# A change to a kernel

A Trainium2 kernel in raw Bass. Each change is traced through the code before it is run; then its result is given, and at the end why.

## The inputs

From the reference program:

~~~python
kernel_name = 'mk_rec_standalone_d1_rec_r8_ecd686'
_drawn_inputs = setup_inputs
def setup_inputs(seed: int=0):
    np.random.seed(seed)
    _w = jnp.asarray
    def _rec_inputs():
        import jax
        import jax.numpy as jnp
        _rk = jax.random.key(seed)
        r_x = jax.random.randint(jax.random.fold_in(_rk, 1), (2500,), 0, 2500, jnp.int32)
        return r_x
    r_x = _rec_inputs()
    def _L0_rec_setup():
        import jax, jax.numpy as jnp
        import numpy as np
        N_NODES = 2500
        N_EDGES = 40000
        D_EMB = 1024
        N_HID = 1024
        N_CLASS = 40
        def _spmm(row, col, val, x):
            msg = val[:, None] * x[col]
            return jax.ops.segment_sum(msg, row, num_segments=N_NODES)
        def _ngcf_layer(row, col, val, x, W1, W2):
            support = _spmm(row, col, val, x)
            return support @ W1 + support * x @ W2
        key = jax.random.key(seed)
        ks = jax.random.split(key, 10)
        x = jnp.arange(N_NODES, dtype=jnp.int64)
        edge_row = jax.random.randint(ks[0], (N_EDGES,), 0, N_NODES, dtype=jnp.int32)
        edge_col = jax.random.randint(ks[1], (N_EDGES,), 0, N_NODES, dtype=jnp.int32)
        edge_val = jax.random.uniform(ks[2], (N_EDGES,), dtype=jnp.float32)
        emb = jax.random.normal(ks[3], (N_NODES, D_EMB), dtype=jnp.float32) * 0.02
        s1 = 1.0 / np.sqrt(D_EMB)
        s2 = 1.0 / np.sqrt(N_HID)
        W1a = jax.random.normal(ks[4], (D_EMB, N_HID), dtype=jnp.float32) * s1
        W2a = jax.random.normal(ks[5], (D_EMB, N_HID), dtype=jnp.float32) * s1
        W1h = jax.random.normal(ks[6], (D_EMB, N_HID), dtype=jnp.float32) * s1
        W2h = jax.random.normal(ks[7], (D_EMB, N_HID), dtype=jnp.float32) * s1
        W1o = jax.random.normal(ks[8], (N_HID, N_CLASS), dtype=jnp.float32) * s2
        W2o = jax.random.normal(ks[9], (N_HID, N_CLASS), dtype=jnp.float32) * s2
        return {'x': x, 'edge_row': edge_row, 'edge_col': edge_col, 'edge_val': edge_val, 'emb': emb, 'W1a': W1a, 'W2a': W2a, 'W1h': W1h, 'W2h': W2h, 'W1o': W1o, 'W2o': W2o}
    _L0_rec_all = _L0_rec_setup()
    _L0_rec_in = {k: v for k, v in _L0_rec_all.items() if k in ('edge_row', 'edge_col', 'edge_val', 'emb', 'W1a', 'W2a', 'W1h', 'W2h', 'W1o', 'W2o')}
    del _L0_rec_all
    return {'r_x': r_x, 'L0_rec_edge_row': _L0_rec_in['edge_row'], 'L0_rec_edge_col': _L0_rec_in['edge_col'], 'L0_rec_edge_val': _L0_rec_in['edge_val'], 'L0_rec_emb': _L0_rec_in['emb'], 'L0_rec_W1a': _L0_rec_in['W1a'], 'L0_rec_W2a': _L0_rec_in['W2a'], 'L0_rec_W1h': _L0_rec_in['W1h'], 'L0_rec_W2h': _L0_rec_in['W2h'], 'L0_rec_W1o': _L0_rec_in['W1o'], 'L0_rec_W2o': _L0_rec_in['W2o']}
def setup_inputs(seed=0):
    import zlib
    import numpy as np
    out = dict(_drawn_inputs(seed))
    spreads = {}
    factors = {'L0_rec_edge_val': 4.305,
     'L0_rec_emb': 3.361,
     'L0_rec_W1h': 3.345,
     'L0_rec_W2h': 8.0,
     'L0_rec_W2o': 8.0}
    for name, (base, spread) in spreads.items():
        noise = np.random.default_rng([zlib.crc32(name.encode()), seed]).standard_normal(out[name].shape)
        drawn = base * np.exp(spread * noise) if base else spread * noise
        out[name] = jnp.asarray(drawn.astype(out[name].dtype))
    for name, factor in factors.items():
        out[name] = (out[name] * factor).astype(out[name].dtype)
    return out
~~~

## The kernel

This version passes the check below. Lines that stand in the diff are not repeated here, as marked.

~~~python
from contextlib import ExitStack
import concourse.bass as bass
from concourse import mybir
DT = mybir.dt
F32, F32R, I32, BF16, F16 = DT.float32, DT.float32r, DT.int32, DT.bfloat16, DT.float16
ALU = mybir.AluOpType
ACT = mybir.ActivationFunctionType
AXIS = mybir.AxisListType
P = 128
N_NODES, N_EDGES, D, N_CLASS = 2500, 40000, 1024, 40
M = 125
BINS = N_NODES // M
EP = 125
EJ = N_EDGES // EP
TILE = 128
PAIR = 2 * TILE
PAIRS = (N_EDGES + BINS * (PAIR - 1)) // PAIR
PAIRS += PAIRS % 2
TILES = 2 * PAIRS
RING = 4
# ... lines 21 to 27 stand in the diff
    h2 = nc.dram_tensor("h2", (N_NODES, D), F32, kind="Internal").ap()
    sources = [emb, h2]
    source_blocks = [t.rearrange("(b p) d -> b p d", p=M) for t in sources]
    h2_blocks = source_blocks[1]
    with ExitStack() as ctx:
        def sb(name, shape, dt):
            return ctx.enter_context(nc.sbuf_tensor(name, shape, dt))
        def sem(name):
            return ctx.enter_context(nc.semaphore(name))
# ... lines 37 to 91 stand in the diff
        LAYERS = (0, 1)
        def both(name):
            return [sem(f"{name}{layer}") for layer in LAYERS]
        row_in = [[sem(f"row_in{layer}_{s}") for s in range(RING)] for layer in LAYERS]
        idx_copied, pairs_asked, gathered = both("idx_copied"), both("pairs_asked"), both("gathered")
# ... lines 97 to 104 stand in the diff
        def bin_bounds(eng, b):
            first = eng.value_load(table[0:1, bass.ds(STARTS + b, 1)], min_val=0, max_val=MAX_PAIR)
            extra = eng.value_load(table[0:1, bass.ds(EXTRAS + b, 1)], min_val=0, max_val=MAX_PAIR)
            return first, extra
# ... lines 109 to 119 stand in the diff
            sp.dma_start(e_row_i, edge_row.rearrange("(p j) -> p j", p=EP)).then_inc(edges_in, 16)
            sp.dma_start(e_col_i, edge_col.rearrange("(p j) -> p j", p=EP)).then_inc(edges_in, 16)
            sp.dma_start(e_val, edge_val.rearrange("(p j) -> p j", p=EP)).then_inc(edges_in, 16)
            for q in range(2 * KC):
                if q >= RING:
                    sp.wait_ge(w_lo_ready, q - RING + 1)
                w = (w1h, w2h)[q // KC]
                c = q % KC
                sp.dma_start(raw[:, q % RING, :], w[c * P:(c + 1) * P, :]).then_inc(w_in[q % RING], 16)
            sp.wait_ge(slots_ready, 1)
            sp.dma_start(w_out[:, 0], w1o.rearrange("(c p) k -> p c k", p=P)).then_inc(w_out_in, 16)
            sp.dma_start(w_out[:, 1], w2o.rearrange("(c p) k -> p c k", p=P)).then_inc(w_out_in, 16)
            total = total_pairs(sp)
            for layer in LAYERS:
                with sp.Fori(0, total, 2) as i:
                    for s in range(RING):
                        sp.wait_ge(row_in[layer][s], i * 8 + 16)
                        sp.sem_inc(gathered[layer], 1)
            sp.wait_ge(result_ready, 1)
            sp.dma_start(out.rearrange("(b p) k -> p b k", p=M), logits).then_inc(stored, 16)
            sp.wait_ge(stored, 16)
        @block_ctx.gpsimd
# ... lines 142 to 148 stand in the diff
            nc.gpsimd.memset(ones[:], 1.0).then_inc(consts_ready, 1)
            pool.wait_ge(consts_ready, 4)
            nc.gpsimd.affine_select(out=lower[:], in_=ones[:], compare_op=ALU.is_gt, fill=0.0, base=0,
                                    pattern=[[1, P]], channel_multiplier=-1).then_inc(consts_ready, 1)
            nc.gpsimd.affine_select(out=ident[:], in_=ones[:], compare_op=ALU.is_equal, fill=0.0, base=0,
                                    pattern=[[1, P]], channel_multiplier=-1).then_inc(consts_ready, 1)
            for q in range(2 * KC):
                pool.wait_ge(w_hi_ready, q + 1)
                nc.gpsimd.tensor_tensor(w_lo[:, q, :], raw[:, q % RING, :], w_hi[:, q, :].bitcast(F32),
                                        ALU.subtract).then_inc(w_lo_ready, 1)
            pool.wait_ge(slots_ready, 1)
            total = total_pairs(pool)
            for layer in LAYERS:
                if layer == 1:
                    pool.wait_ge(h2_stored, 16 * BINS)
                source = sources[layer]
                def gather_pair(i, h, free):
                    if free:
                        pool.wait_ge(msg_lo_ready[layer], i * 2 - 2)
                    nc.gpsimd.tensor_copy(gather_idx[:, 2 * h:2 * h + 2],
                                          slot_col[:, bass.ds(i * 2, 2)]).then_inc(idx_copied[layer], 1)
                    pool.wait_ge(idx_copied[layer], i + 1)
                    pool.sem_inc(pairs_asked[layer], 1)
                    for s in (2 * h, 2 * h + 1):
                        nc.gpsimd.indirect_dma_start(
                            out=raw[:, s, :], out_offset=None, in_=source,
                            in_offset=bass.IndirectOffsetOnAxis(ap=gather_idx[:, s:s + 1], axis=0),
                        ).then_inc(row_in[layer][s], 16)
                for h in range(2):
                    gather_pair(h, h, False)
                with pool.Fori(2, total, 2) as i:
                    i = i.with_bounds(min_val=2, max_val=PAIRS - 2)
                    for h in range(2):
                        gather_pair(i + h, h, True)
        @block_ctx.scalar
        def _(act):
            nc.scalar.preload_act_table_set("natural_log_exp_and_others")
            for q in range(2 * KC):
                act.wait_ge(w_in[q % RING], 16 * (q // RING + 1))
                nc.scalar.activation(w_hi[:, q, :], raw[:, q % RING, :], ACT.Copy).then_inc(w_hi_ready, 1)
            act.wait_ge(slots_ready, 1)
            for layer in LAYERS:
                def load_block(w):
                    act.dma_start(block, source_blocks[layer][bass.ds(w, 1)].rearrange("o p d -> (o p) d")
                                  ).then_inc(block_in[layer], 16)
                def pair(i):
                    slot = act.snap((i & 1) * 2)
                    for s in range(2):
                        act.wait_ge(gathered[layer], i * 2 + s + 1)
                        act.wait_ge(slot_free[layer], i * 2 + s + 1)
                        nc.scalar.activation(msg_hi[:, bass.ds(slot + s, 1), :].rearrange("p o d -> p (o d)"),
# ... lines 200 to 215 stand in the diff
                        nc.scalar.activation(h_out, ps[0:M, OUT_BANK:OUT_BANK + 2, :].rearrange("p n d -> p (n d)"),
                                             ACT.Relu).then_inc(out_ready[layer], 1)
                    else:
                        nc.scalar.activation(logits[:, bass.ds(w, 1), :].rearrange("p o k -> p (o k)"),
                                             ps[0:M, OUT_BANK, 0:N_CLASS], ACT.Copy).then_inc(out_ready[layer], 1)
                def store(w):
                    if layer == 0:
# ... lines 223 to 252 stand in the diff
                    act.wait_ge(h2_stored, 16 * BINS)
                load_block(0)
                step(0, 0, multiplies=False)
                step(1, 1)
                with act.Fori(2, BINS, 2) as b:
                    b = b.with_bounds(min_val=2, max_val=BINS - 2)
                    step(b, 0)
                    step(b + 1, 1)
                step(BINS, 0, sums=False)
                finish(BINS - 1)
                store(BINS - 1)
            act.wait_ge(soft_step, 2)
            nc.scalar.activation(exps, logits, ACT.Exp).then_inc(exp_ready, 1)
            act.wait_ge(soft_step, 3)
            nc.scalar.activation(stat[0:M, 1, :], stat[0:M, 0, :], ACT.Ln).then_inc(ln_ready, 1)
        @block_ctx.vector
        def _(dve):
            steps = [0]
            def then(ins):
                steps[0] += 1
                ins.then_inc(dve_step, 1)
                dve.wait_ge(dve_step, steps[0])
# ... lines 275 to 286 stand in the diff
            for b in range(2, BINS):
                then(nc.vector.scalar_tensor_tensor(out=e_bin, in0=e_rowf, scalar=float(M * b), in1=e_bin,
                                                    op0=ALU.is_ge, op1=ALU.add))
            then(nc.vector.scalar_tensor_tensor(out=e_rloc, in0=e_bin, scalar=-float(M), in1=e_rowf,
                                                op0=ALU.mult, op1=ALU.add))
            then(nc.vector.memset(e_rank, 0.0))
            count = bin_stat[0:EP, 0, :]
            dve.wait_ge(consts_ready, 6)
            ones_row = ones[0:EP, 0:1].broadcast_to([EP, EJ])
            for b in range(BINS):
                then(nc.vector.tensor_scalar(e_ind, e_bin, float(b), None, ALU.is_equal))
                then(nc.vector.tensor_tensor_scan(e_scan, ones_row, e_ind, 0.0, ALU.mult, ALU.add))
# ... lines 299 to 305 stand in the diff
            pairs, incl, first, last = (bin_stat[:, k, :] for k in range(1, 5))
            off = bin_stat[0:EP, 5, :]
            then(nc.vector.tensor_scalar(bin_int[:], totals, float(PAIR - 1), None, ALU.add))
            then(nc.vector.tensor_scalar(bin_int[:], bin_int[:], 8, None, ALU.logical_shift_right))
            then(nc.vector.tensor_scalar(pairs, bin_int[:], 1.0, None, ALU.max))
            then(nc.vector.tensor_tensor_scan(incl, ones[:, 0:1].broadcast_to([P, BINS]), pairs, 0.0, ALU.mult, ALU.add))
            then(nc.vector.tensor_tensor(first, incl, pairs, ALU.subtract))
            then(nc.vector.tensor_scalar(bin_int[:, 0:1], incl[:, BINS - 1:BINS], 1.0, None, ALU.add))
            then(nc.vector.tensor_scalar(bin_int[:, 0:1], bin_int[:, 0:1], 1, 1, ALU.logical_shift_right, ALU.logical_shift_left))
            then(nc.vector.tensor_copy(incl[:, BINS - 1:BINS], bin_int[:, 0:1]))
            then(nc.vector.tensor_tensor(last, incl, first, ALU.subtract))
            nc.vector.tensor_copy(table[:, STARTS:STARTS + BINS], first)
            nc.vector.tensor_copy(table[:, STARTS + BINS:STARTS + BINS + 1], incl[:, BINS - 1:BINS])
            then(nc.vector.tensor_scalar(table[:, EXTRAS:EXTRAS + BINS], last, -1.0, None, ALU.add))
            then(nc.vector.scalar_tensor_tensor(out=off, in0=first[0:EP], scalar=float(PAIR), in1=base,
                                                op0=ALU.mult, op1=ALU.add))
            then(nc.vector.tensor_scalar(off, off, -1.0, None, ALU.add))
            for b in range(BINS):
                then(nc.vector.tensor_scalar(e_tmp, e_bin, float(b), off[:, b:b + 1], ALU.is_equal, ALU.mult))
                then(nc.vector.tensor_tensor(e_rank, e_rank, e_tmp, ALU.add))
            then(nc.vector.tensor_copy(e_pos_i, e_rank))
            then(nc.vector.tensor_scalar(e_tmp_i, e_pos_i, 7, None, ALU.logical_shift_right))
# ... lines 328 to 356 stand in the diff
                    for s in range(2):
                        dve.wait_ge(msg_hi_ready[layer], i * 2 + s + 1)
                        nc.vector.scalar_tensor_tensor(
                            out=msg_lo[:, bass.ds(slot + s, 1), :].rearrange("p o d -> p (o d)"),
                            in0=raw[:, bass.ds(slot + s, 1), :].rearrange("p o d -> p (o d)"),
                            scalar=slot_val[:, bass.ds(i * 2 + s, 1)],
                            in1=msg_hi[:, bass.ds(slot + s, 1), :].rearrange("p o d -> p (o d)").bitcast(F32),
                            op0=ALU.mult, op1=ALU.subtract).then_inc(msg_lo_ready[layer], 1)
                    for s in range(2):
# ... lines 366 to 393 stand in the diff
                step(0, 0, multiplies=False)
                step(1, 1)
                with dve.Fori(2, BINS, 2) as b:
                    b = b.with_bounds(min_val=2, max_val=BINS - 2)
                    step(b, 0)
                    step(b + 1, 1)
                step(BINS, 0, sums=False)
            dve.wait_ge(out_ready[1], BINS)
            maxima = stat[0:M, 0, :]
            nc.vector.tensor_reduce(maxima, logits, AXIS.X, ALU.max).then_inc(soft_step, 1)
            dve.wait_ge(soft_step, 1)
            nc.vector.tensor_tensor(logits, logits, maxima.unsqueeze(2).broadcast_to([M, BINS, N_CLASS]),
                                    ALU.subtract).then_inc(soft_step, 1)
            dve.wait_ge(exp_ready, 1)
            nc.vector.tensor_reduce(maxima, exps, AXIS.X, ALU.add).then_inc(soft_step, 1)
            dve.wait_ge(ln_ready, 1)
            nc.vector.tensor_tensor(logits, logits, stat[0:M, 1, :].unsqueeze(2).broadcast_to([M, BINS, N_CLASS]),
                                    ALU.subtract).then_inc(result_ready, 1)
        @block_ctx.tensor
        def _(pe):
            pe.wait_ge(consts_ready, 6)
            pe.wait_ge(counts_ready, 1)
# ... lines 416 to 433 stand in the diff
                    slot = pe.snap((i & 1) * 2)
                    for s in range(2):
                        pe.wait_ge(msg_lo_ready[layer], i * 2 + s + 1)
                        pe.wait_ge(row_hot_ready[layer], i * 2 + s + 1)
                        for part in (msg_hi, msg_lo):
                            for n in range(2):
                                last = nc.tensor.matmul(
                                    ps[:, SUM_BANK[parity] + n, :], row_hot[:, s, :],
# ... lines 442 to 491 stand in the diff
                    pe.wait_ge(w_out_in, 32)
                step(0, 0, multiplies=False)
                step(1, 1)
                with pe.Fori(2, BINS, 2) as b:
                    b = b.with_bounds(min_val=2, max_val=BINS - 2)
                    step(b, 0)
                    step(b + 1, 1)
                step(BINS, 0, sums=False)
_INS = ["L0_rec_edge_row", "L0_rec_edge_col", "L0_rec_edge_val", "L0_rec_emb",
        "L0_rec_W1h", "L0_rec_W2h", "L0_rec_W1o", "L0_rec_W2o"]
def kernel(**inputs):
    import numpy as np
    import concourse.bacc as bacc
    from concourse.bass_utils import run_bass_kernel_spmd
    nc = bacc.Bacc("TRN2", target_bir_lowering=False, num_devices=1)
    arrays, args = {}, []
    for name in _INS:
        a = np.ascontiguousarray(inputs[name])
        arrays[f"in_{name}"] = a
        args.append(nc.dram_tensor(f"in_{name}", a.shape, mybir.dt.from_np(a.dtype), kind="ExternalInput").ap())
    out = nc.dram_tensor("out", (N_NODES, N_CLASS), F32, kind="ExternalOutput").ap()
    ngcf_kernel(nc, *args, out)
    return run_bass_kernel_spmd(nc, [arrays], core_ids=[0]).results[0]["out"]
~~~

## The check

Each version is built for the chip and then run in the instruction-level simulator with its race detector on. The run must end, and the outputs must be finite and agree with the reference within bounds. A version can fail by a data race, a semaphore race, a deadlock, NaN or inf, wrong values, a read of memory that it has not written, or a refusal by the build. The simulator fills memory that was never written with NaN and refuses most reads of bytes that still belong to an earlier tile.

## Change 1, to the kernel above

~~~diff
--- before.py
+++ after.py
@@ -21,7 +21,12 @@
 KC = D // P
 HALF = 512
 N_FIELDS = 5
+GROUP = 8
 COL_MID = N_NODES // 2
+UNITS = (KC, KC // 2)
+TURN = ({0: [0, 1], 1: [2], 2: [3], 3: [4], 4: [5], 5: [6], 6: [7]}, {0: [0, 1], 3: [2], 4: [3]})
+CONVERT = ({0: [0, 1], 2: [2], 3: [3], 4: [4], 5: [5], 6: [6], 7: [7]}, {2: [0], 3: [1], 6: [2], 7: [3]})
+MULTIPLY = ({1: [0], 2: [1], 3: [2], 4: [3], 5: [4], 6: [5], 7: [6, 7]}, {4: [0], 5: [1], 7: [2, 3]})
 STARTS, EXTRAS = 0, 32
 MAX_PAIR = PAIRS - 1
 def ngcf_kernel(nc, edge_row, edge_col, edge_val, emb, w1h, w2h, w1o, w2o, out):
@@ -37,55 +42,55 @@
         w_hi = sb("w_hi", [P, 2 * KC, D], F32R)
         w_lo = sb("w_lo", [P, 2 * KC, D], F32R)
         raw = sb("raw", [P, RING, D], F32)
+        slot_val = sb("slot_val", [P, TILES], F32)
+        slot_row = sb("slot_row", [P, TILES], F32)
+        slot_col = sb("slot_col", [P, TILES], I32)
+        gather_idx = sb("gather_idx", [P, RING], I32)
+        iota_row = sb("iota_row", [P, P], F32)
+        ident = sb("ident", [P, P], F32)
+        table = sb("table", [P, 64], I32)
+        with ExitStack() as binning:
+            def bin_sb(name, shape, dt):
+                return binning.enter_context(nc.sbuf_tensor(name, shape, dt))
+            edge = bin_sb("edge", [P, 8, EJ], F32)
+            edge_16 = bin_sb("edge_16", [P, N_FIELDS + 1, EJ], F16)
+            hot_hi = bin_sb("hot_hi", [P, 2, GROUP, TILES], F16)
+            hot_place = bin_sb("hot_place", [P, P, GROUP], F16)
+            hot_lo = bin_sb("hot_lo", [P, 2, N_FIELDS, P, GROUP], F16)
+            iota_place = bin_sb("iota_place", [P, P, GROUP], F16)
+            iota_hi = bin_sb("iota_hi", [P, TILES], F16)
+            lower = bin_sb("lower", [P, P], F32)
+            ones = bin_sb("ones", [P, P], F32)
+            bin_stat = bin_sb("bin_stat", [P, 6, BINS], F32)
+            bin_int = bin_sb("bin_int", [P, BINS], I32)
+        e_row_i, e_col_i = edge[0:EP, 0].bitcast(I32), edge[0:EP, 1].bitcast(I32)
+        e_pos_i, e_tmp_i = e_row_i, e_col_i
+        e_val, e_rowf, e_bin, e_ind, e_scan, e_tmp = (edge[0:EP, n] for n in range(2, 8))
+        e_rank, e_hi = e_rowf, e_ind
+        fields_bf, fields_f16 = edge_16[0:EP, 0:3].bitcast(BF16), edge_16[0:EP, 3:5]
+        e_rloc, e_colc, e_lo = (edge_16[0:EP, n] for n in range(3, 6))
         msg_hi = sb("msg_hi", [P, RING, D], F32R)
         msg_lo = sb("msg_lo", [P, RING, D], F32R)
         row_hot = sb("row_hot", [P, 2, P], F32R)
         conv_hi = sb("conv_hi", [P, 2, 2, P], F32R)
         conv_lo = sb("conv_lo", [P, 2, 2, P], F32R)
-        slots = sb("slots", [P, 3, TILES], F32)
-        slot_val, slot_row, slot_col = slots[:, 0, :], slots[:, 1, :], slots[:, 2, :].bitcast(I32)
-        hots_16 = slots[:, :, :].rearrange("p f t -> p (f t)").bitcast(F16)
-        hot_hi = hots_16[:, 0:2 * TILES].rearrange("p (s t) -> p s t", s=2)
-        hot_lo = hots_16[:, 2 * TILES:2 * TILES + 2 * N_FIELDS * P].rearrange(
-            "p (s f l) -> p s f l", s=2, f=N_FIELDS)
-        gather_idx = sb("gather_idx", [P, RING], I32)
-        iota_row = sb("iota_row", [P, P], F32)
-        iota_lo = sb("iota_lo", [P, P], F16)
-        iota_hi = sb("iota_hi", [P, TILES], F16)
-        ident = sb("ident", [P, P], F32)
-        lower = sb("lower", [P, P], F32)
-        ones = sb("ones", [P, P], F32)
-        table = sb("table", [P, 64], I32)
-        bin_stat = sb("bin_stat", [P, 8, BINS], F32)
-        bin_int = sb("bin_int", [P, BINS], I32)
+        support_sb = sb("support", [P, D], F32)
+        block_sb = sb("own_rows", [P, D], F32)
+        h_sb = sb("h_sb", [P, D], F32)
+        w_out = sb("w_out", [P, 2, KC, N_CLASS], F32)
+        logits_sb = sb("logits", [P, BINS, N_CLASS], F32)
         stat = sb("stat", [P, 2, BINS], F32)
-        region = sb("region", [P, 4608], F32)
-        def edge_array(n):
-            return region[0:EP, n * EJ:(n + 1) * EJ]
-        e_row_i, e_col_i = edge_array(0).bitcast(I32), edge_array(1).bitcast(I32)
-        e_pos_i, e_tmp_i = e_row_i, e_col_i
-        e_val, e_rowf, e_bin = edge_array(2), edge_array(3), edge_array(4)
-        e_rank = e_rowf
-        fields = [edge_array(7), edge_array(8), edge_array(9), edge_array(5), edge_array(6)]
-        v_hi, v_mid, v_lo, e_rloc, e_colc = fields
-        e_ind, e_scan, e_tmp = edge_array(10), edge_array(11), edge_array(12)
-        e_hi, e_lo = e_ind, e_scan
-        e_half = region[0:EP, 12 * EJ:12 * EJ + EJ // 2].bitcast(BF16)
-        support = region[0:M, 0:D]
-        block = region[0:M, D:2 * D]
-        h_out = region[0:M, 2 * D:3 * D]
-        conv_f32 = region[:, 2 * D:2 * D + 512].rearrange("p (r s m) -> p r s m", r=2, s=2)
-        w_out = region[:, 3 * D:3 * D + 2 * KC * N_CLASS].rearrange("p (w c k) -> p w c k", w=2, c=KC)
-        LOG0 = 3 * D + 2 * KC * N_CLASS
-        logits = region[0:M, LOG0:LOG0 + BINS * N_CLASS].rearrange("p (b k) -> p b k", b=BINS)
-        exps = region[0:M, 0:BINS * N_CLASS].rearrange("p (b k) -> p b k", b=BINS)
+        support, block, h_out = support_sb[0:M], block_sb[0:M], h_sb[0:M]
+        conv_f32 = h_sb[:, :].rearrange("p (r s m) -> p r s m", r=2, s=4)
+        logits = logits_sb[0:M]
+        exps = support_sb[0:M, 0:BINS * N_CLASS].rearrange("p (b k) -> p b k", b=BINS)
         ps = ctx.enter_context(nc.psum_tensor("ps", [P, 8, HALF], F32))
         BASE_BANK, FIELD_BANK = 0, 1
         SUM_BANK, OUT_BANK, T_BANK = (0, 2), 4, 6
         edges_in, consts_ready, counts_ready, base_ready = (
             sem("edges_in"), sem("consts_ready"), sem("counts_ready"), sem("base_ready"))
-        hot_ready, hot_used, slots_ready, table_ready = (
-            sem("hot_ready"), sem("hot_used"), sem("slots_ready"), sem("table_ready"))
+        place_ready, hot_ready, hot_used, slots_ready = (
+            sem("place_ready"), sem("hot_ready"), sem("hot_used"), sem("slots_ready"))
         w_in = [sem(f"w_in{s}") for s in range(RING)]
         w_hi_ready, w_lo_ready, w_out_in = sem("w_hi_ready"), sem("w_lo_ready"), sem("w_out_in")
         dve_step = sem("dve_step")
@@ -97,8 +102,8 @@
         msg_hi_ready, msg_lo_ready, row_hot_ready = both("msg_hi_ready"), both("msg_lo_ready"), both("row_hot_ready")
         slot_free = both("slot_free")
         block_in, support_ready, product_ready = both("block_in"), both("support_ready"), both("product_ready")
-        turned, conv_hi_ready, conv_lo_ready = both("turned"), both("conv_hi_ready"), both("conv_lo_ready")
-        chunk_done, out_ready = both("chunk_done"), both("out_ready")
+        turned, conv_hi_ready, conv_lo_ready = both("turned"), both("conv_hi_ready"), sem("conv_lo_ready")
+        unit_done, out_ready = both("unit_done"), both("out_ready")
         h2_stored = sem("h2_stored")
         soft_step, exp_ready, ln_ready, result_ready, stored = (
             sem("soft_step"), sem("exp_ready"), sem("ln_ready"), sem("result_ready"), sem("stored"))
@@ -109,11 +114,17 @@
         def total_pairs(eng):
             return eng.value_load(table[0:1, STARTS + BINS:STARTS + BINS + 1], min_val=2, max_val=PAIRS)
         def portion(eng, first, extra, c, pair):
-            lo = eng.snap(first + 1 + ((extra * c) >> 3))
-            hi = eng.snap(first + 1 + ((extra * (c + 1)) >> 3))
+            lo = eng.snap(first + 1 + ((extra * c + KC - 1) >> 3))
+            hi = eng.snap(first + 1 + ((extra * (c + 1) + KC - 1) >> 3))
             with eng.If(lo < hi):
                 with eng.Fori(lo, hi) as i:
                     pair(i.with_bounds(min_val=1, max_val=MAX_PAIR))
+        def unit_chunks(layer, u):
+            size = KC // UNITS[layer]
+            return range(u * size, (u + 1) * size)
+        def turned_unit(layer, u):
+            n = 2 * KC // UNITS[layer]
+            return ps[:, T_BANK + u % 2, 0:n * P].rearrange("p (s m) -> p s m", s=n)[:, :, 0:M]
         block_ctx = ctx.enter_context(nc.Block())
         @block_ctx.sync
         def _(sp):
@@ -142,7 +153,7 @@
         def _(pool):
             nc.gpsimd.iota(iota_row[:], pattern=[[1, P]], base=0, channel_multiplier=0,
                            allow_small_or_imprecise_dtypes=True).then_inc(consts_ready, 1)
-            nc.gpsimd.iota(iota_lo[:], pattern=[[1, P]], base=0, channel_multiplier=0,
+            nc.gpsimd.iota(iota_place[:], pattern=[[1, P], [0, GROUP]], base=0, channel_multiplier=0,
                            allow_small_or_imprecise_dtypes=True).then_inc(consts_ready, 1)
             nc.gpsimd.iota(iota_hi[:], pattern=[[1, TILES]], base=0, channel_multiplier=0,
                            allow_small_or_imprecise_dtypes=True).then_inc(consts_ready, 1)
@@ -200,16 +211,15 @@
                                              raw[:, bass.ds(slot + s, 1), :].rearrange("p o d -> p (o d)"),
                                              ACT.Copy, scale=slot_val[:, bass.ds(i * 2 + s, 1)],
                                              ).then_inc(msg_hi_ready[layer], 1)
-                def convert(w, c):
-                    q = w * KC + c
+                def convert(w, u):
+                    q = w * UNITS[layer] + u
                     act.wait_ge(turned[layer], q + 1)
                     if not isinstance(q, int) or q >= 2:
-                        act.wait_ge(chunk_done[layer], q - 1)
-                    turned_c = ps[:, T_BANK + c % 2, 0:2 * P].rearrange("p (s m) -> p s m", s=2)[:, :, 0:M]
-                    to = (conv_hi, conv_f32)[layer][:, c % 2, :, 0:M]
-                    nc.scalar.activation(to, turned_c, ACT.Copy).then_inc(conv_hi_ready[layer], 1)
+                        act.wait_ge(unit_done[layer], q - 1)
+                    nc.scalar.activation((conv_hi, conv_f32)[layer][:, u % 2, :, 0:M], turned_unit(layer, u),
+                                         ACT.Copy).then_inc(conv_hi_ready[layer], 1)
                 def finish(w):
-                    act.wait_ge(chunk_done[layer], w * KC + KC)
+                    act.wait_ge(unit_done[layer], (w + 1) * UNITS[layer])
                     if layer == 0:
                         if not isinstance(w, int) or w >= 1:
                             act.wait_ge(h2_stored, w * 16)
@@ -223,30 +233,32 @@
                         act.wait_ge(out_ready[layer], w + 1)
                         act.dma_start(h2_blocks[bass.ds(w, 1)].rearrange("o p d -> (o p) d"), h_out
                                       ).then_inc(h2_stored, 16)
+                def leave(b, parity, end, later):
+                    act.wait_ge(slot_free[layer], end * 2 + RING)
+                    if later:
+                        act.wait_ge(turned[layer], (b - 1) * UNITS[layer])
+                    nc.scalar.activation(
+                        support, ps[0:M, SUM_BANK[1 - parity]:SUM_BANK[1 - parity] + 2, :].rearrange("p n d -> p (n d)"),
+                        ACT.Copy).then_inc(support_ready[layer], 1)
                 def step(b, parity, sums=True, multiplies=True):
                     w = b - 1
                     later = not isinstance(b, int) or b >= 2
                     if sums:
                         first, extra = bin_bounds(act, b)
                         pair(first)
-                    if multiplies:
-                        end = first if sums else total_pairs(act)
-                        act.wait_ge(slot_free[layer], end * 2 + RING)
-                        if later:
-                            act.wait_ge(turned[layer], w * KC)
-                        nc.scalar.activation(
-                            support, ps[0:M, SUM_BANK[1 - parity]:SUM_BANK[1 - parity] + 2, :].rearrange("p n d -> p (n d)"),
-                            ACT.Copy).then_inc(support_ready[layer], 1)
-                        convert(w, 0)
-                        if later:
-                            finish(w - 1)
+                    end = first if sums else total_pairs(act)
                     for c in range(KC):
                         if sums:
                             portion(act, first, extra, c, pair)
-                        if multiplies and c < KC - 1:
-                            convert(w, c + 1)
-                        if multiplies and c == 0 and later:
-                            store(w - 1)
+                        if multiplies:
+                            if c == 0:
+                                leave(b, parity, end, later)
+                            for u in CONVERT[layer].get(c, []):
+                                convert(w, u)
+                            if c == 0 and later:
+                                finish(w - 1)
+                            if c == 1 and later:
+                                store(w - 1)
                     if multiplies and sums:
                         load_block(b)
                 if layer == 1:
@@ -275,12 +287,10 @@
             for layer in LAYERS:
                 dve.sem_inc(slot_free[layer], RING)
             dve.wait_ge(edges_in, 48)
-            rest = e_val
-            for part in (v_hi, v_mid, v_lo):
-                then(nc.vector.tensor_copy(e_half, rest))
-                then(nc.vector.tensor_copy(part, e_half))
-                if part is not v_lo:
-                    then(nc.vector.tensor_tensor(e_val, rest, part, ALU.subtract))
+            for k in range(3):
+                then(nc.vector.tensor_copy(fields_bf[:, k], e_val))
+                if k < 2:
+                    then(nc.vector.tensor_tensor(e_val, e_val, fields_bf[:, k], ALU.subtract))
             nc.vector.tensor_scalar(e_colc, e_col_i, -float(COL_MID), None, ALU.add)
             then(nc.vector.tensor_copy(e_rowf, e_row_i))
             then(nc.vector.tensor_scalar(e_bin, e_rowf, float(M), None, ALU.is_ge))
@@ -299,7 +309,7 @@
                 nc.vector.tensor_copy(count[:, b:b + 1], e_scan[:, EJ - 1:EJ])
                 then(nc.vector.tensor_tensor(e_tmp, e_ind, e_scan, ALU.mult))
                 then(nc.vector.tensor_tensor(e_rank, e_rank, e_tmp, ALU.add))
-            nc.vector.tensor_copy(bin_stat[:, 7, 0:1], ones[:, 0:1]).then_inc(counts_ready, 1)
+            dve.sem_inc(counts_ready, 1)
             dve.wait_ge(base_ready, 1)
             base = ps[0:EP, BASE_BANK, 0:BINS]
             totals = ps[:, BASE_BANK, 64:64 + BINS]
@@ -328,29 +338,37 @@
             then(nc.vector.tensor_copy(e_hi, e_tmp_i))
             then(nc.vector.tensor_scalar(e_tmp_i, e_pos_i, TILE - 1, None, ALU.bitwise_and))
             then(nc.vector.tensor_copy(e_lo, e_tmp_i))
-            def hots(j, s, free):
+            def hots(g, s, free):
                 if free:
-                    dve.wait_ge(hot_used, j - 1)
-                nc.vector.tensor_scalar(hot_hi[0:EP, s, :], iota_hi[0:EP, :], e_hi[:, bass.ds(j, 1)], None, ALU.is_equal)
+                    dve.wait_ge(hot_used, g - 1)
+                columns = bass.ds(g * GROUP, GROUP)
+                def by_place(values):
+                    return values.unsqueeze(1).broadcast_to([EP, P, GROUP])
+                nc.vector.tensor_tensor(hot_place[0:EP], iota_place[0:EP], by_place(e_lo[:, columns]),
+                                        ALU.is_equal).then_inc(place_ready, 1)
+                for u in range(GROUP):
+                    nc.vector.tensor_scalar(hot_hi[0:EP, s, u, :], iota_hi[0:EP, :], e_hi[:, bass.ds(g * GROUP + u, 1)],
+                                            None, ALU.is_equal)
+                dve.wait_ge(place_ready, g + 1)
                 for f in range(N_FIELDS):
-                    to = hot_lo[0:EP, s, f, :]
-                    last = nc.vector.tensor_scalar(to.bitcast(BF16) if f < 3 else to, iota_lo[0:EP, :],
-                                                   e_lo[:, bass.ds(j, 1)], fields[f][:, bass.ds(j, 1)],
-                                                   ALU.is_equal, ALU.mult)
+                    to = hot_lo[0:EP, s, f]
+                    last = nc.vector.tensor_tensor(
+                        to.bitcast(BF16) if f < 3 else to, hot_place[0:EP],
+                        by_place((fields_bf[:, f] if f < 3 else fields_f16[:, f - 3])[:, columns]), ALU.mult)
                 last.then_inc(hot_ready, 1)
-            for j in range(4):
-                hots(j, j % 2, j >= 2)
-            with dve.Fori(4, EJ, 4) as j:
-                j = j.with_bounds(min_val=4, max_val=EJ - 4)
-                for u in range(4):
-                    hots(j + u, u % 2, True)
-            dve.wait_ge(hot_used, EJ)
+            for g in range(2):
+                hots(g, g % 2, False)
+            with dve.Fori(2, EJ // GROUP, 2) as g:
+                g = g.with_bounds(min_val=2, max_val=EJ // GROUP - 2)
+                for u in range(2):
+                    hots(g + u, u, True)
+            dve.wait_ge(hot_used, EJ // GROUP)
             slot_field = [ps[:, FIELD_BANK + f, 0:TILES] for f in range(N_FIELDS)]
-            then(nc.vector.tensor_copy(slot_val, slot_field[0]))
-            then(nc.vector.tensor_tensor(slot_val, slot_val, slot_field[1], ALU.add))
-            then(nc.vector.tensor_tensor(slot_val, slot_val, slot_field[2], ALU.add))
-            then(nc.vector.tensor_copy(slot_row, slot_field[3]))
-            nc.vector.tensor_scalar(slot_col, slot_field[4], float(COL_MID), None, ALU.add).then_inc(slots_ready, 1)
+            then(nc.vector.tensor_copy(slot_val[:], slot_field[0]))
+            then(nc.vector.tensor_tensor(slot_val[:], slot_val[:], slot_field[1], ALU.add))
+            then(nc.vector.tensor_tensor(slot_val[:], slot_val[:], slot_field[2], ALU.add))
+            then(nc.vector.tensor_copy(slot_row[:], slot_field[3]))
+            nc.vector.tensor_scalar(slot_col[:], slot_field[4], float(COL_MID), None, ALU.add).then_inc(slots_ready, 1)
             for layer in LAYERS:
                 def pair(i):
                     slot = dve.snap((i & 1) * 2)
@@ -366,28 +384,27 @@
                         dve.wait_ge(slot_free[layer], i * 2 + s + 3)
                         nc.vector.tensor_scalar(row_hot[:, s, :], iota_row[:], slot_row[:, bass.ds(i * 2 + s, 1)],
                                                 None, ALU.is_equal).then_inc(row_hot_ready[layer], 1)
-                def convert(w, c):
-                    if layer == 0:
-                        dve.wait_ge(conv_hi_ready[layer], w * KC + c + 1)
-                        turned_c = ps[:, T_BANK + c % 2, 0:2 * P].rearrange("p (s m) -> p s m", s=2)[:, :, 0:M]
-                        nc.vector.tensor_tensor(conv_lo[:, c % 2, :, 0:M], turned_c,
-                                                conv_hi[:, c % 2, :, 0:M].bitcast(F32),
-                                                ALU.subtract).then_inc(conv_lo_ready[layer], 1)
+                def convert(w, u):
+                    dve.wait_ge(conv_hi_ready[layer], w * UNITS[layer] + u + 1)
+                    nc.vector.tensor_tensor(conv_lo[:, u % 2, :, 0:M], turned_unit(layer, u),
+                                            conv_hi[:, u % 2, :, 0:M].bitcast(F32),
+                                            ALU.subtract).then_inc(conv_lo_ready, 1)
                 def step(b, parity, sums=True, multiplies=True):
-                    w = b - 1
                     if sums:
                         first, extra = bin_bounds(dve, b)
                         pair(first)
-                    if multiplies:
-                        dve.wait_ge(support_ready[layer], b)
-                        dve.wait_ge(block_in[layer], b * 16)
-                        nc.vector.tensor_tensor(block, support, block, ALU.mult).then_inc(product_ready[layer], 1)
-                        convert(w, 0)
                     for c in range(KC):
                         if sums:
                             portion(dve, first, extra, c, pair)
-                        if multiplies and c < KC - 1:
-                            convert(w, c + 1)
+                        if multiplies:
+                            if c == 0:
+                                dve.wait_ge(support_ready[layer], b)
+                                dve.wait_ge(block_in[layer], b * 16)
+                                nc.vector.tensor_tensor(block, support, block, ALU.mult
+                                                        ).then_inc(product_ready[layer], 1)
+                            if layer == 0:
+                                for u in CONVERT[layer].get(c, []):
+                                    convert(b - 1, u)
                 if layer == 0:
                     dve.wait_ge(dve_step, steps[0])
                     dve.wait_ge(slots_ready, 1)
@@ -416,18 +433,20 @@
             nc.tensor.matmul(ps[0:EP, BASE_BANK, 0:BINS], lower[0:EP, 0:EP], bin_stat[0:EP, 0, :], start=True, stop=True)
             nc.tensor.matmul(ps[:, BASE_BANK, 64:64 + BINS], ones[0:EP, :], bin_stat[0:EP, 0, :],
                              start=True, stop=True).then_inc(base_ready, 1)
-            def scatter(j, s, start):
-                pe.wait_ge(hot_ready, j + 1)
-                for f in range(N_FIELDS):
-                    hot = hot_lo[0:EP, s, f, :]
-                    last = nc.tensor.matmul(ps[:, FIELD_BANK + f, 0:TILES], hot.bitcast(BF16) if f < 3 else hot,
-                                            hot_hi[0:EP, s, :], start=start, stop=True, skip_group_check=True)
+            def scatter(g, s, first):
+                pe.wait_ge(hot_ready, g + 1)
+                for u in range(GROUP):
+                    for f in range(N_FIELDS):
+                        hot = hot_lo[0:EP, s, f, :, u]
+                        last = nc.tensor.matmul(ps[:, FIELD_BANK + f, 0:TILES], hot.bitcast(BF16) if f < 3 else hot,
+                                                hot_hi[0:EP, s, u, :], start=first and u == 0, stop=True,
+                                                skip_group_check=True)
                 last.then_inc(hot_used, 1)
-            for j in range(4):
-                scatter(j, j % 2, j == 0)
-            with pe.Fori(4, EJ, 4) as j:
-                for u in range(4):
-                    scatter(j + u, u % 2, False)
+            for g in range(2):
+                scatter(g, g % 2, g == 0)
+            with pe.Fori(2, EJ // GROUP, 2) as g:
+                for u in range(2):
+                    scatter(g + u, u, False)
             pe.wait_ge(slots_ready, 1)
             for layer in LAYERS:
                 def pair(i, parity, start):
@@ -442,50 +461,49 @@
                                     part[:, bass.ds(slot + s, 1), n * HALF:(n + 1) * HALF].rearrange("p o d -> p (o d)"),
                                     start=start and s == 0 and part is msg_hi, stop=True, skip_group_check=True)
                         last.then_inc(slot_free[layer], 1)
-                def turn(w, c):
-                    q = w * KC + c
+                conv_ready = (conv_lo_ready, conv_hi_ready[1])[layer]
+                def turn(w, u):
+                    q = w * UNITS[layer] + u
                     if not isinstance(q, int) or q >= 2:
-                        pe.wait_ge((conv_lo_ready, conv_hi_ready)[layer][layer], q - 1)
-                    for k, rows in enumerate((support, block)):
-                        last = nc.tensor.transpose(ps[:, T_BANK + c % 2, k * P:k * P + M],
+                        pe.wait_ge(conv_ready, q - 1)
+                    for k, (c, rows) in enumerate((c, rows) for c in unit_chunks(layer, u) for rows in (support, block)):
+                        last = nc.tensor.transpose(ps[:, T_BANK + u % 2, k * P:k * P + M],
                                                    rows[:, c * P:(c + 1) * P], ident[0:M, 0:M])
                     last.then_inc(turned[layer], 1)
-                def chunk(w, c):
-                    q = w * KC + c
-                    pe.wait_ge((conv_lo_ready, conv_hi_ready)[layer][layer], q + 1)
-                    if c == 0 and (not isinstance(w, int) or w >= 1):
+                def multiply(w, u):
+                    pe.wait_ge(conv_ready, w * UNITS[layer] + u + 1)
+                    if u == 0 and (not isinstance(w, int) or w >= 1):
                         pe.wait_ge(out_ready[layer], w)
-                    for k in range(2):
+                    for k, (c, of) in enumerate((c, of) for c in unit_chunks(layer, u) for of in range(2)):
                         if layer == 0:
-                            hi, lo = conv_hi[:, c % 2, k, 0:M], conv_lo[:, c % 2, k, 0:M]
+                            hi, lo = conv_hi[:, u % 2, k, 0:M], conv_lo[:, u % 2, k, 0:M]
                             for x, y in ((hi, w_hi), (hi, w_lo), (lo, w_hi)):
                                 for n in range(2):
                                     last = nc.tensor.matmul(
-                                        ps[0:M, OUT_BANK + n, :], x, y[:, k * KC + c, n * HALF:(n + 1) * HALF],
-                                        start=c == 0 and k == 0 and x is hi and y is w_hi, stop=True, skip_group_check=True)
+                                        ps[0:M, OUT_BANK + n, :], x, y[:, of * KC + c, n * HALF:(n + 1) * HALF],
+                                        start=c == 0 and of == 0 and x is hi and y is w_hi, stop=True, skip_group_check=True)
                         else:
-                            last = nc.tensor.matmul(ps[0:M, OUT_BANK, 0:N_CLASS], conv_f32[:, c % 2, k, 0:M],
-                                                    w_out[:, k, c, :], start=c == 0 and k == 0, stop=True,
+                            last = nc.tensor.matmul(ps[0:M, OUT_BANK, 0:N_CLASS], conv_f32[:, u % 2, k, 0:M],
+                                                    w_out[:, of, c, :], start=c == 0 and of == 0, stop=True,
                                                     skip_group_check=True)
-                    last.then_inc(chunk_done[layer], 1)
+                    last.then_inc(unit_done[layer], 1)
                 def step(b, parity, sums=True, multiplies=True):
-                    w = b - 1
                     if sums:
                         first, extra = bin_bounds(pe, b)
                         if not isinstance(b, int) or b >= 2:
                             pe.wait_ge(support_ready[layer], b - 1)
                         pair(first, parity, True)
-                    if multiplies:
-                        pe.wait_ge(support_ready[layer], b)
-                        pe.wait_ge(product_ready[layer], b)
-                        turn(w, 0)
                     for c in range(KC):
                         if sums:
                             portion(pe, first, extra, c, lambda i: pair(i, parity, False))
                         if multiplies:
-                            if c < KC - 1:
-                                turn(w, c + 1)
-                            chunk(w, c)
+                            if c == 0:
+                                pe.wait_ge(support_ready[layer], b)
+                                pe.wait_ge(product_ready[layer], b)
+                            for u in MULTIPLY[layer].get(c, []):
+                                multiply(b - 1, u)
+                            for u in TURN[layer].get(c, []):
+                                turn(b - 1, u)
                 if layer == 0:
                     pe.wait_ge(w_lo_ready, 2 * KC)
                 else:
~~~

### Trace

1. Hunks in order.
 - Constants: `GROUP`, `UNITS = (8, 4)`, and the `TURN`, `CONVERT`, `MULTIPLY` tables.
 - SBUF: `region` and `slots` are replaced by separate tensors; a `binning` stack closes before `msg_hi` and later tensors are allocated.
 - Semaphores: `place_ready` in, `table_ready` out, `conv_lo_ready` single, `chunk_done` becomes `unit_done`.
 - `portion` rounds up; `turned_unit` is new; Pool's iota fills `iota_place`.
 - ACT: `convert`, `finish`, `leave`, `step` reordered.
 - DVE: field split, `sem_inc(counts_ready)`, grouped `hots`, slot copies, `convert`, `step`.
 - PE: `scatter`, `turn`, `multiply`, `step`.

2. Space per partition. PAIRS = 45100 // 256 = 176, TILES = 352, EJ = 320.
 - Kept from the start: w_hi 65536 + w_lo 65536 + raw 16384 + slots 3×1408 + gather_idx 16 + iota_row 512 + ident 512 + table 256 = 152976.
 - Binning: edge 10240, edge_16 3840, hot_hi 11264, hot_place 2048, hot_lo 20480, iota_place 2048, iota_hi 704, lower 512, ones 512, bin_stat 480, bin_int 80 = 52208.
 - Layer set: msg 32768, row_hot 1024, conv 4096, support, block and h_sb 12288, w_out 2560, logits 3200, stat 160 = 56096.
 - If the closed stack returns its bytes, the peak is 152976 + 56096 = 209072. The Trainium skill's SBUF page gives about 208 KiB usable, so about 3,800 bytes remain. It fits, with room for small padding.

3. Can a layer tensor be written while binning still uses its bytes? By offset, `msg_hi` covers edge, edge_16 and part of hot_hi; `block` lies in hot_lo; `w_out` covers the end of iota_hi, lower, ones, bin_stat and bin_int.
 - SP issues the `w_out` DMAs after `sp.wait_ge(slots_ready, 1)`. ACT, PE and DVE also wait on `slots_ready` before their layers.
 - DVE increments it with its last binning instruction, after `dve.wait_ge(hot_used, EJ // GROUP)`, so PE's hot reads are done.
 - PE's reads of lower, ones and bin_stat precede `base_ready`, which DVE awaited. Pool's reads of ones precede `consts_ready` 6, which DVE awaited. The edge DMAs precede `edges_in` 48.
 - All paths lead to `slots_ready`. The tensors' contexts close before instructions name them, but the handles keep their addresses; nothing printed shows a refusal.

4. `dve.sem_inc(counts_ready, 1)` is a sequencer operation replacing an engine increment. Could it fire before `count` is written? After the last `tensor_copy(count[:, b:b + 1], ...)` come two `then(...)` calls, each waiting for a later DVE instruction to complete. The queue is strict FIFO, so the count is complete. The removed copy used index 7 of `bin_stat`; indices left are 0 to 5, within the new size 6.

5. Field split. Array 2 is `e_val`; k = 0, 1, 2 write `fields_bf[:, k]` in BF16 and subtract in F32, each under `then`. `e_colc` spans -1250..1249 and `e_rloc` 0..124, exact in F16. `e_lo` (0..127, F16) is edge_16 row 5, distinct from rows 0 to 4; `e_hi` reuses `e_ind` after its last use in the offset loop. Values survive.

6. `hots`, g = 0: `hot_place` [125,128,8] = (l == e_lo column u), incrementing `place_ready` to 1; eight `hot_hi` writes; `wait_ge(place_ready, 1)`; five multiplies. That wait matters, since the skill's VectorE page says the DRAIN does not make a same-engine read-after-write safe; it is present.
 - g = 1 goes to s = 1 without a hot_used wait. g = 2 waits hot_used ≥ 1, so scatter(0) has read s = 0. Middle g = 20 waits 19; g = 39 waits 38. The loop 2..38 by 2 covers all 40 groups, and the final wait is 40.
 - Column indices reach 39·8 + 7 = 319. Correct.

7. `hot_place` is single. Does group g+1 overwrite it while group g still reads? hot_used ≥ g proves only scatter(g-1), so no semaphore covers it. Reader and writer are both DVE instructions: the queue is strict FIFO and the page says the next op does not start until the pipe empties, the warned hazard being a late write seen stale by a read. Here the read comes first and the later write cannot overtake it. A detector that demanded a semaphore for this would flag it; the mechanism itself is safe. This remains the leading doubt.

8. `scatter`: lhsT `hot_lo[..., :, u]` is 128 columns of step 8, rhs `hot_hi[0:EP, s, u, :]` is 352 columns. Field f has its own bank 1..5. `start=first and u == 0` is true once per bank, at g = 0, u = 0; 319 later matmuls per bank accumulate. Mixed BF16 and F16 operands are as before. The output, 352 fp32, fits a bank.

9. `portion`: c = 0 begins at 7 >> 3 = 0 and c = 7 ends at (8·extra + 7) >> 3 = extra. Neighbouring bounds share one formula, so each pair is visited once. Extra = 7: one pair for each of c = 0..6, none in c = 7. ACT, DVE and PE use the same function.

10. Layer 0 step b = 1. ACT runs pair(first) and portion 0, then `leave` waits slot_free ≥ end·2 + 4, meaning all of bin 0 is multiplied; PE reaches that without waiting on `leave`. PE after portion 0 waits support_ready 1 and product_ready 1; DVE's product waits on support and block_in 16. PE turns 0, 1; ACT converts 0, 1; DVE follows. c = 1: PE multiply 0, turn 2 (conv ≥ 1). c = 2: multiply 1, turn 3 (conv ≥ 2); ACT convert 2 needs turned 3 and unit_done 1, both from PE's c = 1. In general convert u at c = u needs turn u and multiply u-2, both at PE c = u-1. At c = 7, multiply 7 needs convert 7, which needs unit_done 6 (multiply 5, PE c = 6). No cycle.

11. Step b ≥ 2: ACT `finish(w - 1)` waits unit_done w·8, complete from the prior step, then out_ready becomes w; PE's multiply 0 waits out_ready ≥ w at c = 1. ACT store follows at c = 1. `leave` waits turned ≥ (b-1)·8 before overwriting support. SUM_BANK[parity] reuse is guarded by support_ready ≥ b-1. `load_block(b)` comes after convert 7, which waited for the last turn, so block is free.

12. Layer 1, 4 units: turn 2 (c = 3) needs convert 0 (ACT c = 2); turn 3 (c = 4) needs convert 1 (c = 3); convert 2 (c = 6) needs multiply 0 (PE c = 4); convert 3 (c = 7) needs multiply 1 (c = 5); multiplies 2, 3 are at c = 7. No cycle. `unit_done` q-1 protects conv_f32[u % 2], and unit counts are even, so parity holds across blocks. Four transposes end at column 3·128 + 125 = 509 of 512. The (c, of) order matches (c, rows), and start occurs only at c = 0, of = 0. conv_f32 aliases h_sb, whose last store is covered by `act.wait_ge(h2_stored, 16 * BINS)`.

13. T_BANK: turn q waits conv_ready q-1, in layer 0 the DVE count, which follows ACT's read. So neither reader collides with the next transpose. The softmax's exps in support_sb come after out_ready[1] = 20, past every support read.

14. Weighing: the counts agree and the slot reuse closes. The riskiest accesses are the single `hot_place`, closed by DVE order with its `place_ready` read guard, and the reused binning bytes, closed by `slots_ready`. The forecast is a pass.

Verdict before the run: it passes the check (chance of passing: 82 in 100).

### Result

The version failed with a data race.

~~~text
RaceCondition: Single-core race (core 0)
WRITE(hot_place) without proper synchronization with prior op READ(hot_place) which is DVE instruction #201, but this WRITE is only synchronized with DVE instructions through #188.
Prior Instruction I-5520 : DVE TensorTensor out=[dt.float16@hot_lo_set+4096:[[10240, 125], [1, 1024]]] in=[dt.float16@hot_place_set:[[1024, 125], [1, 1024]], dt.float16@edge_16_set+1280:[[1920, 125], [0, 128], [1, 8]]] op=AluOpType.mult  update:S[hot_ready]++1
Current Instruction I-5521 : DVE TensorTensor out=[dt.float16@hot_place_set:[[1024, 125], [1, 1024]]] in=[dt.float16@iota_place_set:[[1024, 125], [1, 1024]], dt.float16@edge_16_set+1608:[[1920, 125], [0, 128], [1, 8]]] op=AluOpType.is_equal  update:S[place_ready]++1
~~~

## Trying a fix

Step 7 named this pair and cleared it wrongly: #201 is group 0's fifth multiply (`hot_lo` +4096), I-5521 group 1's compare (`edge_16` +1608). `dve.wait_ge(place_ready, g + 1)` proves only group 0's compare #188; single `hot_place` set it off. `hot_ready` ≥ g, incremented by #201, must precede each later group compare.

~~~diff
--- before.py
+++ after.py
@@ -342,4 +342,6 @@
                 if free:
                     dve.wait_ge(hot_used, g - 1)
+                if not isinstance(g, int) or g >= 1:
+                    dve.wait_ge(hot_ready, g)
                 columns = bass.ds(g * GROUP, GROUP)
                 def by_place(values):
~~~

Before group g's compare, `hot_ready` at g proves that group g-1's last multiply finished, and the four multiplies before it in the same queue. The count comes from DVE itself, before this wait, so no cycle arises: g = 1 awaits 1, g = 39 awaits 39. No bytes are added. A second fault in the reordered layer steps may still be hidden, but their waits close in the trace. Chance of passing: 82 in 100.

The patched version passed the check.

The pass confirms that ordering each compare after the previous group's multiplies removes the reported race, and that no second fault lay behind it for this check; the patched version was not run on a chip. The patch keeps the grouping and the two slots of `hot_hi` and `hot_lo`. A second copy of `hot_place`, chosen by `s`, is an untested alternative: `hot_used` would then order its reuse.

## Why change 1 failed

The detector's rule decides: a DVE write over bytes that an earlier DVE instruction reads needs a semaphore wait that proves that read complete, or an explicit drain between the two. Before the change `iota_lo` was constant, and `hot_used` guarded both rewritten slots. On a chip the harm is unclear: the Trainium skill's VectorE page says the next op waits for an empty pipe, yet that one not held starts earlier, and its no-fence measurements are read-after-write.

The trace in hindsight. Step 7 found the pair and then closed it: "the later write cannot overtake it". It conceded "no semaphore covers it" and that a detector "would flag it", but let an argument about the chip decide a check that includes a race detector. That argument also left out the page's qualification that a next op that is not held starts earlier.

The printed code showed the convention: `then` waits on `dve_step` after DVE instructions, and even `place_ready` is waited for within the same engine. Step 14 repeated the error with "closed by DVE order with its `place_ready` read guard"; that guard orders the compare before the multiplies of the same group, not after those of the previous group.

Step 6 checked the `hot_used` values correctly, but they protect `hot_hi` and `hot_lo`, which have two slots. The SBUF sum of step 2 recounts to 209072 and stands. Step 5 misplaced the last use of `e_ind`: it is in the counting loop, not the offset loop, which does no harm. Step 5 also has the subtraction run for k = 2, where `if k < 2` skips it; that does no harm either.

To carry over. When a change adds a buffer that later trips rewrite, check that a semaphore wait or an explicit drain orders each rewrite after the last read of the bytes it covers, even when both are on VectorE; queue order did not satisfy this race detector.
